# A change to a kernel

A Trainium2 kernel in raw Bass. Each change is traced through the code before it is run; then its result is given, and at the end why.

## The inputs

The reference program's inputs, by name, type and shape:

~~~text
L0_attn_x: float32 [2, 1024, 128]
L0_attn_Wq: float32 [128, 128]
L0_attn_bq: float32 [128]
L0_attn_Wk: float32 [128, 128]
L0_attn_bk: float32 [128]
L0_attn_Wv: float32 [128, 128]
L0_attn_bv: float32 [128]
L0_ffn_router_w: float32 [8, 128]
L0_ffn_w1: float32 [8, 128, 512]
L0_ffn_b1: float32 [8, 512]
L0_ffn_w2: float32 [8, 512, 128]
L0_ffn_b2: float32 [8, 128]
L0_c: float32 [2, 128]
L0_wmod: float32 [128, 768]
L1_attn_Wq: float32 [128, 1024]
L1_attn_Wk: float32 [128, 1024]
L1_attn_Wv: float32 [128, 1024]
L1_attn_Wo: float32 [1024, 128]
L1_attn_rel_emb: float32 [32, 16]
L1_ffn_wi: float32 [512, 128]
L1_ffn_bi: float32 [512]
L1_ffn_wo: float32 [128, 512]
L1_ffn_bo: float32 [128]
L1_ffn_lora_A: float32 [8, 16, 128]
L1_ffn_lora_B: float32 [8, 512, 16]
L1_ffn_gate_w: float32 [8, 128]
L1_ffn_gate_b: float32 [8]
L1_c: float32 [2, 128]
L1_wmod: float32 [128, 768]
~~~

## The kernel

This version passes the check below. Parts that the changes do not touch are left out, as marked.

~~~python
from contextlib import ExitStack
import numpy as np
import concourse.bass as bass
from concourse import mybir
F32 = mybir.dt.float32
F32R = mybir.dt.float32r
BF16 = mybir.dt.bfloat16
U32 = mybir.dt.uint32
I32 = mybir.dt.int32
ALU = mybir.AluOpType
ACT = mybir.ActivationFunctionType
AX = mybir.AxisListType
P = 128
B, S, D = 2, 1024, 128
TB = S // P
NT = B * TB
E = 8
F = 512
FC = F // P
N = B * S
CAP = -(-3 * N // (2 * E))
# ... lines 22 to 26 left out
EPS = 1e-5
# ... lines 28 to 49 left out
def build(nc, rel_hot, L0_attn_x, L0_attn_Wq, L0_attn_bq, L0_attn_Wk, L0_attn_bk, L0_attn_Wv, L0_attn_bv,
# ... lines 51 to 54 left out
    with ExitStack() as ctx:
# ... lines 56 to 64 left out
        with nc.sbuf_tensor("rows_mod", [P, NT, D], F32) as rows_mod:
            pass
        masked = sb("masked", [P, 2, 2, 512], F32R)
        with nc.sbuf_tensor("arena", [P, 8 * N], F32) as arena:
# ... lines 69 to 75 left out
        mod = sb("mod", [P, 2, B, 4, D])
        modc = sb("modc", [P, 2, 4, B])
        bst = sb("bst", [P, NT, 6])
        mv = sb("mv", [P, NT, 2])
# ... lines 80 to 83 left out
        with nc.sbuf_tensor("first", [P, 4, S], F32) as first:
            pass
        qk0 = sb("qk0", [P, 4, S], F32R)
        with nc.sbuf_tensor("probsT", [P, 2, 2, TB, P], F32) as probsT:
# ... lines 88 to 100 left out
        st = sb("st", [P, 8, NT])
        iota8 = st[:, 1, 0:E]
# ... lines 103 to 110 left out
        before = part(arena, 15876, 64).bitcast(BF16)
        ones = part(arena, 15940, 64).bitcast(BF16)
        hot1b = part(arena, 16004, 68).bitcast(BF16).rearrange("p (t e) -> p t e", e=E)
# ... lines 114 to 116 left out
        iota_c = part(arena, 16120, E)
# ... lines 118 to 137 left out
        tmp1 = tmp[:, 0:NT, :]
        rows0 = first[:, 0:2, :].rearrange("p a (t d) -> p (a t) d", d=D)
# ... lines 140 to 144 left out
        rt = V1[:, 1, 1:7, :].rearrange("p a (t e) -> p a t e", e=E)
        routers = (rt, V1[:, 0, 1:7, :].rearrange("p a (t e) -> p a t e", e=E))
# ... lines 147 to 150 left out
        zero_rows = part(arena, 11264, E * CAP)
        SC = [ps("SC0", 2 * 512), ps("SC1", 2 * 512)]
        PTW = ps("PT", 2 * 512)
        PT = [PTW[:, 0:512], PTW[:, 512:1024]]
# ... lines 155 to 157 left out
        four = [PT[0], PT[1], CX[:, :], MI[:, :]]
        vec_banks = [PT[0], SC[0][:, 0:512], PT[1], SC[1][:, 0:512]]
        four_sc = [SC[0][:, 0:512], SC[0][:, 512:1024], SC[1][:, 0:512], SC[1][:, 512:1024]]
        sems = {}
        def ev(name):
            if name not in sems:
                sems[name] = ctx.enter_context(nc.semaphore("s_" + name))
            return sems[name]
        C_B1, C_BQ, C_BK, C_BI, C_C, C_RW, C_GW, NROWS = 0, 32, 33, 34, 38, 42, 50, 58
        C_BQS = 58
        WI, LA, WO, LB = 0, 4, 5, 9
        def y_bank(k, t):
            return (MI if k == 3 and t >= 2 else CX)[:, t * P:(t + 1) * P]
        def bc_rows(ap, n):
# ... lines 172 to 177 stand in the diff
            return 2 * (k // 2) + 1 - k % 2
# ... lines 179 to 185 stand in the diff
        fill_banks = [PT[0], PT[1], four_sc[3], CX[:, :], MI[:, :], four_sc[1],
                      PT[1], four_sc[1], four_sc[3], four_sc[2], PT[1], four_sc[1]]
        order0 = list(range(TB)) + list(range(NT - 1, TB - 1, -1))
        issued0 = (0, 1, 3, 4, 2, 5, 6, 7, 8, 9, 10, 11)
# ... lines 190 to 196 left out
        def load_weights(sp, p):
            for n, w in enumerate((L1_attn_Wq, L1_attn_Wk, L1_attn_Wv)):
                sp.dma_start(wpair[:, p % 2, n, :], w[:, bass.ts(p, P)]).then_inc(ev("ld_pair"), 16)
# ... lines 200 to 204 left out
        def slots_of(u):
            return {1: second_slots, 2: third_slots}.get(u, chunk_slots)
# ... lines 207 to 221 left out
        def rows_bank(n, k):
            if n == 3 and k >= 2:
                return (MI[:, :], PT[1])[k - 2]
            if n == 2 and k >= 2:
                return MI[:, :]
            if n == 0:
                return four_sc[(0, 1, 1, 3)[k]]
            if n == 1:
                return four_sc[(3, 1, 0, 2)[k]]
            return four_sc[k]
# ... lines 232 to 248 left out
        def dve_chunk(dve, u, c):
# ... lines 250 to 254 left out
            dve.scalar_tensor_tensor(out=qk[u % 2][:, k + 1, q * CK:(q + 1) * CK], in0=chunk_bank(u, c),
                                     scalar=-1.0 if kind == "q" else 1.0,
                                     in1=qk[u % 2][:, k, q * CK:(q + 1) * CK].bitcast(F32),
                                     op0=ALU.mult, op1=ALU.subtract).then_inc(ev("low_out"), 1)
        def pool_chunk(pool, u, c):
# ... lines 260 to 269 left out
            pool.tensor_tensor(qk[u % 2][:, k + 1, at], raw_qk[:, c % 2, :], qk[u % 2][:, k, at].bitcast(F32),
                               ALU.subtract).then_inc(ev("low_out"), 1)
        def pe_chunk(pe, u, c):
# ... lines 273 to 276 left out
            if c == 0 and u == 1:
                pe.wait_ge(ev("hT_ready"), 12)
# ... lines 279 to 301 left out
        def pe_scores(pe, n):
# ... lines 303 to 307 left out
            if n == 0:
                pe.wait_ge(ev("hT_ready"), 10)
# ... lines 310 to 406 left out
        def act_turned_half(act, n):
# ... lines 408 to 410 left out
            act.copy(turned_out(n, 1)[:, 1, :, :], PT[1][:, :].rearrange("p (t q) -> p t q", t=TB)).then_inc(ev("ptB_half"), 1)
# ... lines 412 to 442 left out
        def dve_biased(dve, n, hd):
# ... lines 444 to 450 left out
            dve.tensor_tensor_reduce(soft[:, n % RING, hd, :], SC[hd][:, :], strips[:, u // B % 2, hd, i * P:i * P + S], 1.0, 3.4e38,
                                     ALU.add, ALU.min, nmax[:, j:j + 1]).then_inc(ev("nmax_done"), 1)
        def dve_turned(dve, n):
# ... lines 454 to 456 left out
            dve.tensor_copy(turned_out(n, 1)[:, 0, :, :], PT[0][:, :].rearrange("p (t q) -> p t q", t=TB)).then_inc(ev("ptB_out"), 1)
        def dve_wo(dve, g):
# ... lines 459 to 461 left out
            for hd, bank in ((1, MI[:, 0:2 * P]), (0, CX[:, 2 * P:4 * P])):
                dve.wait_ge(ev("woA_full" if hd == 0 else "woB_full"), g + 1)
                dve.tensor_tensor(wo_out[:, g % 2, hd, :, :], bank.rearrange("p (t d) -> p t d", d=D),
                                  bc_rows(rinv[:, hd, 2 * g % 8:2 * g % 8 + 2], D),
                                  ALU.mult).then_inc(ev("woA_out" if hd == 0 else "woB_out"), 1)
        def dve_slot(dve, n):
# ... lines 468 to 472 left out
            if n >= 4 and n % 2 == 0:
                g = (n - 4) // 2
                dve.wait_ge(ev("exp_done"), 4 * g + 4)
                if g >= 4:
# ... lines 477 to 483 stand in the diff
                        ins.then_inc(ev("h_ready"), 1)
            if 0 <= n < TILES:
                dve_turned(dve, n)
        def pool_add(pool, g):
# ... lines 488 to 490 left out
            pool.tensor_tensor(x[:, t0:t0 + 2, :], x[:, t0:t0 + 2, :], wo_out[:, g % 2, 1, :, :], ALU.add).then_inc(ev("x_half"), 1)
            pool.wait_ge(ev("x_half"), g + 1)
            pool.wait_ge(ev("woA_out"), g + 1)
            pool.tensor_tensor(x[:, t0:t0 + 2, :], x[:, t0:t0 + 2, :], wo_out[:, g % 2, 0, :, :], ALU.add).then_inc(ev("x_added"), 1)
# ... lines 495 to 502 left out
        def _(sp):
            sp.dma_start(x[:, tiles(0), :], L0_attn_x[0].rearrange("(t p) d -> p t d", p=P)).then_inc(ev("ld_x0"), 16)
# ... lines 505 to 515 left out
            sp.dma_start(x[:, tiles(1), :], L0_attn_x[1].rearrange("(t p) d -> p t d", p=P)).then_inc(ev("ld_x1"), 16)
# ... lines 517 to 525 left out
            sp.dma_start(slots_in[0:E * CAP, :].rearrange("(p r) d -> p (r d)", p=P), zero_rows).then_inc(ev("slots_zeroed"), 16)
# ... lines 527 to 530 left out
            sp.wait_ge(ev("scattered"), 16 * NT)
            for e in range(E):
                sp.dma_start(slot_rows[:, e * CT:(e + 1) * CT, :],
                             slots_in[e * CAP:(e + 1) * CAP, :].rearrange("(t p) d -> p t d", p=P)).then_inc(ev("slots_loaded%d" % e), 16)
            sp.wait_ge(ev("pv0"), NT)
            sp.wait_ge(ev("scores0"), NT)
# ... lines 537 to 565 left out
        def _(pool):
            steps = [0]
            def link(ins):
                steps[0] += 1
                ins.then_inc(ev("pool_step"), 1)
                pool.wait_ge(ev("pool_step"), steps[0])
            link(pool.memset(ident[:, :], 0.0))
            pool.affine_select(out=ident[:, :], in_=ident[:, :], compare_op=ALU.not_equal, fill=1.0, base=0,
                               pattern=[[-1, P]], channel_multiplier=1).then_inc(ev("consts"), 1)
            link(pool.memset(mask0, 0.0))
            pool.affine_select(out=mask0[:, S - P:S], in_=mask0[:, S - P:S], compare_op=ALU.is_ge, fill=FAR, base=0,
                               pattern=[[-1, P]], channel_multiplier=1).then_inc(ev("consts"), 1)
            link(pool.memset(before, 1.0))
            pool.affine_select(out=before, in_=before, compare_op=ALU.is_gt, fill=0.0, base=0,
                               pattern=[[1, P]], channel_multiplier=-1).then_inc(ev("consts"), 1)
            pool.memset(hot1b[:, 0, :], 0.0).then_inc(ev("consts"), 1)
            pool.memset(ones, 1.0).then_inc(ev("consts"), 1)
            pool.iota(iota8, [[1, E]], base=-E, channel_multiplier=0,
                      allow_small_or_imprecise_dtypes=True).then_inc(ev("consts"), 1)
            pool.iota(iota_n, [[P, NT]], base=E * CAP, channel_multiplier=1,
                      allow_small_or_imprecise_dtypes=True).then_inc(ev("consts"), 1)
            pool.iota(iota_c, [[CAP, E]], base=0, channel_multiplier=0,
                      allow_small_or_imprecise_dtypes=True).then_inc(ev("consts"), 1)
            pool.memset(zero_rows, 0.0).then_inc(ev("zeros"), 1)
            def gate(layer, m, scratch):
                g = mod[:, layer, :, m, :]
                up, down, pos = [scratch[:, 2 * k:2 * k + 2, :] for k in range(3)]
                pool.tensor_scalar(pos, g, 0.0, None, ALU.is_ge)
                pool.tensor_scalar(up, g, 0.25, None, ALU.max)
                link(pool.tensor_scalar(down, g, -0.25, None, ALU.min))
                link(pool.tensor_tensor(up, up, down, ALU.subtract))
                link(pool.tensor_tensor(up, up, pos, ALU.mult))
                link(pool.tensor_tensor(g, up, down, ALU.add))
            def inverse_roots(some):
                var, half, y, t = st[:, 2, some], st[:, 3, some], st[:, 5, some], st[:, 4, some]
                link(pool.tensor_scalar(y.bitcast(I32), var.bitcast(I32), -0.5, 1597463007.0, ALU.mult, ALU.add))
                link(pool.tensor_scalar(half, var, -0.5, None, ALU.mult))
                for k in range(3):
                    link(pool.tensor_tensor(t, y, y, ALU.mult))
                    link(pool.tensor_tensor(t, t, half, ALU.mult))
                    link(pool.tensor_scalar(t, t, 1.5, None, ALU.add))
                    ins = pool.tensor_tensor(y, y, t, ALU.mult)
                    if k < 2:
                        link(ins)
                ins.then_inc(ev("inverse_ready"), 1)
            def scatter(b):
                pool.wait_ge(ev("slot_numbers"), b + 1)
# ... lines 613 to 620 stand in the diff
            pool.tensor_tensor(bvg, bc_tiles(bvb, B), mod[:, 0, :, 0, :], ALU.mult).then_inc(ev("gate0_folded"), 1)
            gate(0, 3, rows_mod)
            link(pool.tensor_scalar(mod[:, 0, :, 2, :], mod[:, 0, :, 2, :], 1.0, None, ALU.add))
            pool.sem_inc(ev("mod0_ready"), 1)
            pool.wait_ge(ev("var_ready"), batches_until(1, 0))
            inverse_roots(tiles(0))
# ... lines 627 to 632 stand in the diff
            scatter(1)
            pool.wait_ge(ev("mod_copied"), 4)
            gate(1, 0, tmp[:, 24:30, :])
            pool.wait_ge(ev("ld_wo"), 16)
            for b in range(B):
                pool.tensor_tensor(wog[:, b, :, :], woall[:, :, :], bc_tiles(mod[:, 1, b, 0, :], PAIRS), ALU.mult).then_inc(ev("wog_ready"), 1)
            gate(1, 3, tmp[:, 24:30, :])
            pool.sem_inc(ev("mod1_ready"), 1)
# ... lines 641 to 646 left out
            pool.wait_ge(ev("h_ready"), 10)
            gather(1)
            for q in (2, 3):
                rows_in = tmp1[:, quarter(q), :]
                pool.wait_ge(ev("gathered%d" % q), 16 * 4)
                link(pool.tensor_tensor(rows_in, rows_in, bc_rows(st[:, 7, quarter(q)], D), ALU.mult))
                link(pool.tensor_tensor(rows_in, rows_in, bc_tiles(mod[:, 0, 1, 3, :], 4), ALU.mult))
                pool.tensor_tensor(x[:, quarter(q), :], x[:, quarter(q), :], rows_in, ALU.add).then_inc(ev("x_gathered"), 1)
            pool.wait_ge(ev("var_ready"), batches_until(2, 1))
            inverse_roots(tiles(1))
            def split_weights(w):
# ... lines 658 to 660 left out
                pool.tensor_tensor(w_parts[:, w, 1, :], full, w_parts[:, w, 0, :].bitcast(F32),
                                   ALU.subtract).then_inc(ev("ffn_w_split"), 1)
            def split_rows(k):
                pool.wait_ge(ev("hT_ready"), 12 + k + 1)
                at = slice(k * 512, (k + 1) * 512)
                link(pool.tensor_copy(h_ffn[0][:, at], hT[:, at]))
                pool.tensor_tensor(h_ffn[1][:, at], hT[:, at], h_ffn[0][:, at].bitcast(F32),
                                   ALU.subtract).then_inc(ev("ffn_h_split"), 1)
            def gate_weights():
                pool.wait_ge(ev("wT_ready"), 3)
                for b in range(B):
                    g = mod[:, 1, b, 3, :]
                    link(pool.tensor_tensor(bo_gated[:, b, :], bob, g, ALU.mult))
                    pool.tensor_tensor(bo_gated[:, b, :], bo_gated[:, b, :], bo_gated[:, b, :], ALU.add)
                    pool.tensor_tensor(wo_gated[:, b, :, :], wT[:, WO:WO + FC, :], bc_tiles(g, FC), ALU.mult).then_inc(ev("wo_gated"), 1)
            for n in range(-2, TILES + 4):
# ... lines 677 to 681 left out
                if n == TILES - 4:
                    pool.wait_ge(ev("var_ready"), batches_until(3, 0))
                    inverse_roots(tiles(0))
                if n == TILES - 2:
                    pool.wait_ge(ev("h_ready"), 14)
# ... lines 687 to 692 left out
        def _(act):
# ... lines 694 to 699 left out
            def norm_out(n, batches=(0, 1), halves=(0, 1)):
                layer, m = n // 2, 2 * (n % 2)
                if n == 0:
                    act.wait_ge(ev("modc_ready"), 2)
# ... lines 704 to 710 stand in the diff
                    act.activation(dst, rows_bank(n, k), ACT.Identity,
                                   scale=modc[:, layer, m + 1, k // 2:k // 2 + 1],
                                   bias=modc[:, layer, m, k // 2:k // 2 + 1]).then_inc(ev("hT_ready"), 1)
            def mod_out(layer):
                for b in range(B):
                    act.wait_ge(ev("mod_full"), 2 * layer + b + 1)
                    act.copy(mod[:, layer, b, :, :].rearrange("p m d -> p (m d)"),
                             four_sc[(2, 3, 1, 3)[2 * layer + b]]).then_inc(ev("mod_copied"), 1)
            def fills_out(b):
                for f, (kind, fb, half) in enumerate(fills0):
# ... lines 721 to 723 left out
                    dst = (q0T if kind == "q" else k0T)[:, b * S + half * 512:b * S + half * 512 + 512]
# ... lines 725 to 734 left out
            def turned0(j):
                act.wait_ge(ev("pt0_full"), j + 1)
                if j >= 4:
                    act.wait_ge(ev("pv0"), j - 3)
                at = (j % 4) * TB
                act.copy(tmp[:, at:at + width0(j) // P, :].rearrange("p k q -> p (k q)"),
                         PTW[:, 0:width0(j)]).then_inc(ev("pt0_out"), 1)
            norm_out(0, (0,), (0,))
            mod_out(0)
            norm_out(0, (0,), (1,))
            act.wait_ge(ev("bq_scaled"), 1)
# ... lines 746 to 757 stand in the diff
                    exp0(i)
                if i >= 5:
                    turned0(i - 2)
                if i == 14:
                    norm_out(1, (0,))
            def vec_out(k):
                act.wait_ge(ev("vec_full"), k + 1)
                act.mul(vec_sb[:, k * 512:(k + 1) * 512], vec_banks[k][0:H, :], -1.0).then_inc(ev("vec_ready"), 1)
            def exp_logits0(b):
# ... lines 767 to 774 stand in the diff
            vec_out(3)
            mod_out(1)
            for e in range(E):
                for c in range(FC):
# ... lines 779 to 781 left out
                    act.activation(gelu[:, e % 2, c, 0:CAP], four_sc[c][:, 0:CAP], ACT.Gelu,
                                   bias=cols[:, e * FC + c:e * FC + c + 1]).then_inc(ev("gelu_out"), 1)
            for k in range(2):
                act.wait_ge(ev("var_quarter"), k + 1)
                act.activation(st[:, 3, quarter(k)], st[:, 2, quarter(k)], ACT.Sqrt).then_inc(ev("root_quarter"), 1)
                if k == 0:
                    norm_out(2, (0,), (0,))
# ... lines 789 to 791 left out
            norm_out(2, (0,), (1,))
# ... lines 793 to 803 left out
            norm_out(2, (1,), (0,))
# ... lines 805 to 808 left out
            norm_out(2, (1,), (1,))
# ... lines 810 to 816 left out
            norm_out(3, (0,))
# ... lines 818 to 827 left out
            def relu_out(k, j):
                for c in range(FC):
# ... lines 830 to 833 left out
                    act.activation(act_r[:, j, c, :], four_sc[n % 4], ACT.Relu,
                                   bias=cols[:, C_BI + c:C_BI + c + 1]).then_inc(ev("relu_out"), 1)
            router_exp(2, tiles(0))
# ... lines 837 to 842 left out
            norm_out(3, (1,))
            relu_out(1, 1)
            router_exp(3, tiles(1))
# ... lines 846 to 850 left out
        def _(dve):
            steps = [0]
            def link(ins):
                steps[0] += 1
# ... lines 855 to 865 stand in the diff
                        dve.wait_ge(ev("ld_x%d" % b), 16)
                    if n == 3:
                        dve.wait_ge(ev("x_added"), GROUPS - 4 + 4 * b)
                    for t in range(b * TB, b * TB + TB):
                        ins = dve.bn_stats(bst[:, t, :], x[:, t, :])
                    link(ins)
                    norm_variance(n, b)
            def inverse_roots(some):
                var, half, y, t = st[:, 2, some], st[:, 3, some], st[:, 5, some], st[:, 4, some]
                link(ts(y.bitcast(I32), var.bitcast(I32), -0.5, 1597463007.0, ALU.mult, ALU.add))
                link(ts(half, var, -0.5, None, ALU.mult))
                for _ in range(3):
                    link(tt(t, y, y, ALU.mult))
                    link(tt(t, t, half, ALU.mult))
                    link(dve.scalar_tensor_tensor(out=y, in0=t, scalar=1.5, in1=y, op0=ALU.add, op1=ALU.mult))
            def rows_out(some, h=h):
                for t in range(some.start, some.stop):
                    ins = ts(h[:, t, :], x[:, t, :], mv[:, t, 0:1], st[:, 5, t:t + 1], ALU.subtract, ALU.mult)
                    if t % 4 == 3:
                        ins.then_inc(ev("h_ready"), 1)
            def silu():
                dve.wait_ge(ev("silu_exp"), 1)
                link(ts(siluT, siluT, 1.0, None, ALU.add))
                link(dve.reciprocal(siluT, siluT))
                tt(siluT, siluT, cols[:, C_C:C_C + 4], ALU.mult).then_inc(ev("silu_ready"), 1)
                ts(cols[:, C_BQS:C_BQS + 1], cols[:, C_BQ:C_BQ + 1], -QK_SCALE, None, ALU.mult).then_inc(ev("bq_scaled"), 1)
            def mod_columns(layer):
# ... lines 893 to 895 left out
                ts(modc[:, layer, 1:4:2, :], view[:, 1:4:2, :], 1.0, None, ALU.add).then_inc(ev("modc_ready"), 1)
            def values0(f):
                kind, b, half = fills0[f]
                t0 = b * TB + 4 * half
                dve.wait_ge(ev("gate0_folded"), 1)
                dve.wait_ge(ev("proj0_full"), issued0.index(f) + 1)
                tt(v0[:, t0:t0 + 4, :], fill_banks[f].rearrange("p (t d) -> p t d", d=D), bc_tiles(bvg[:, b, :], 4),
                   ALU.add).then_inc(ev("v0_out"), 1)
            def biased0(i):
# ... lines 905 to 908 left out
                dve.tensor_tensor_reduce(exps0[i % 4][:, 0:w], scores_bank0(i)[:, 0:w], mask0[:, S - w:S], 1.0, 3.4e38,
                                         ALU.add, ALU.min, nmax[:, i % 4:i % 4 + 1]).then_inc(ev("nmax0"), 1)
            def added0(j):
                t = order0[j]
                dve.wait_ge(ev("exp0"), j + 1)
                link(dve.reciprocal(rinv[:, 0, j % 8:j % 8 + 1], rsum[:, 0, j % 8:j % 8 + 1]))
                dve.wait_ge(ev("pv0"), j + 1)
                dve.scalar_tensor_tensor(out=x[:, t, :], in0=CX0[j % 2], scalar=rinv[:, 0, j % 8:j % 8 + 1], in1=x[:, t, :],
                                         op0=ALU.mult, op1=ALU.add).then_inc(ev("att0_out"), 1)
# ... lines 918 to 938 stand in the diff
                dve.wait_ge(ev("logits_full"), b + 1)
                link(red(st[:, 7, some], lg, AX.X, ALU.max))
                link(tt(rt[:, 0, some, :], lg, bc_rows(st[:, 7, some], E), ALU.subtract))
                dve.sem_inc(ev("logits_shifted"), 1)
# ... lines 943 to 953 stand in the diff
                dve.wait_ge(ev("ranks_full"), b + 1)
                link(tt(rt[:, 1, some, :], rt[:, 2, some, :], ranks, ALU.mult))
                link(red(st[:, 4, some], rt[:, 1, some, :], AX.X, ALU.add))
                tt(st[:, 3, some], st[:, 4, some], st[:, 5, some], ALU.is_le)
                link(tt(st[:, 6, some], st[:, 4, some], iota_n[:, some], ALU.subtract))
                link(tt(st[:, 6, some], st[:, 6, some], st[:, 3, some], ALU.mult))
                tt(slot_s[:, some], st[:, 6, some], iota_n[:, some], ALU.add).then_inc(ev("slot_numbers"), 1)
                tt(slot_g[:, some], st[:, 4, some], st[:, 5, some], ALU.min).then_inc(ev("gather_numbers"), 1)
            def slot_weights(b):
                some = tiles(b)
                dve.wait_ge(ev("router_exp"), b + 1)
                link(red(st[:, 6, some], rt[:, 3, some, :], AX.X, ALU.add))
                link(dve.reciprocal(st[:, 6, some], st[:, 6, some]))
# ... lines 967 to 978 stand in the diff
            added0(1)
            values0(8)
            values0(11)
            for i in range(4, NT):
# ... lines 983 to 992 stand in the diff
            stats0(NT - 4)
            router_choice(0)
            added0(NT - 3)
            stats0(NT - 3)
            added0(NT - 2)
            stats0(NT - 2)
# ... lines 999 to 1007 stand in the diff
            tt(rows_mod[:, tiles(1), :], rows_mod[:, tiles(1), :], bc_tiles(mod[:, 0, 1, 1, :], TB), ALU.add).then_inc(ev("rows_mod_ready"), 1)
            router_choice(1)
            slot_places(1)
            for b in range(B):
# ... lines 1012 to 1015 left out
            def norm_scaled(some):
                root, var = st[:, 3, some], st[:, 2, some]
                link(dve.reciprocal(st[:, 4, some], root))
                link(tt(st[:, 4, some], st[:, 4, some], var, ALU.mult))
                link(tt(st[:, 4, some], st[:, 4, some], root, ALU.add))
                link(ts(st[:, 4, some], st[:, 4, some], 0.5, None, ALU.mult))
                link(dve.reciprocal(st[:, 5, some], st[:, 4, some]))
                for t in range(some.start, some.stop):
                    ins = ts(h[:, t, :], x[:, t, :], mv[:, t, 0:1], st[:, 5, t:t + 1], ALU.subtract, ALU.mult)
                    if t % 4 == 3:
                        ins.then_inc(ev("h_ready"), 1)
            def router_shift(step, some, lg):
                r = routers[1]
                dve.wait_ge(ev("logits_full"), step + 1)
                dve.wait_ge(ev("ld_ffn"), 16 * 9)
                link(tt(r[:, 0, some, :], lg, bc_tiles(gbb, some.stop - some.start), ALU.add))
                link(red(st[:, 7, some], r[:, 0, some, :], AX.X, ALU.max))
                tt(r[:, 0, some, :], r[:, 0, some, :], bc_rows(st[:, 7, some], E), ALU.subtract).then_inc(ev("logits_shifted"), 1)
            def router_probs(step, some):
                r = routers[1]
                dve.wait_ge(ev("router_exp"), step + 1)
                link(red(st[:, 6, some], r[:, 1, some, :], AX.X, ALU.add))
                link(dve.reciprocal(st[:, 6, some], st[:, 6, some]))
                link(tt(r[:, 0, some, :], r[:, 1, some, :], bc_rows(st[:, 6, some], E), ALU.mult))
            def first_max(r, some, best, hot):
                n = some.stop - some.start
                link(red(st[:, best, some], r[:, 0, some, :], AX.X, ALU.max))
                link(tt(r[:, 1, some, :], r[:, 0, some, :], bc_rows(st[:, best, some], E), ALU.is_equal))
                link(tt(r[:, 1, some, :], r[:, 1, some, :], bc_tiles(iota8, n), ALU.mult))
                link(red(st[:, 6, some], r[:, 1, some, :], AX.X, ALU.min))
                link(tt(r[:, hot, some, :], bc_tiles(iota8, n), bc_rows(st[:, 6, some], E), ALU.is_equal))
            def router_choices(some):
                r = routers[1]
                first_max(r, some, 7, 2)
                link(dve.scalar_tensor_tensor(out=r[:, 0, some, :], in0=r[:, 2, some, :], scalar=-2.0, in1=r[:, 0, some, :],
                                              op0=ALU.mult, op1=ALU.add))
                first_max(r, some, 5, 3)
                tt(r[:, 3, some, :], r[:, 3, some, :], r[:, 2, some, :], ALU.subtract)
                link(tt(st[:, 7, some], st[:, 7, some], st[:, 5, some], ALU.add))
            def slots_out_of_bank(e):
                dve.wait_ge(ev("slots_turned"), e + 1)
                dve.tensor_copy(slotT[:, e * CAP:(e + 1) * CAP], (CX, MI)[e % 2][:, 0:CAP]).then_inc(ev("slotT_ready"), 1)
            for e in range(2):
                slots_out_of_bank(e)
            for e in range(E):
# ... lines 1061 to 1063 left out
                tt(slot_rows[:, e * CT:(e + 1) * CT, :], PT[e % 2][:, 0:CAP].rearrange("p (t d) -> p t d", d=D),
                   bc_tiles(b2b[:, e, :], CT), ALU.add).then_inc(ev("expert_out"), 1)
            def scaled_tile(t):
                dve.wait_ge(ev("gathered_tile%d" % t), 16)
                return dve.scalar_tensor_tensor(out=tmp1[:, t, :], in0=tmp1[:, t, :], scalar=st[:, 7, t:t + 1],
                                                in1=mod[:, 0, t // TB, 3, :], op0=ALU.mult, op1=ALU.mult)
            def added_tiles(a, b):
                link(tt(x[:, a:b, :], x[:, a:b, :], tmp1[:, a:b, :], ALU.add))
# ... lines 1072 to 1074 left out
                for t in range(a, b):
                    ins = dve.bn_aggr(mv[:, t, :], bst[:, t, :])
                link(ins)
            def quarter_variance(q):
                ts(st[:, 2, quarter(q)], mv[:, quarter(q), 1], EPS, None, ALU.add).then_inc(ev("var_quarter"), 1)
                dve.wait_ge(ev("var_quarter"), q + 1)
            def quarter_rows(q):
                dve.wait_ge(ev("root_quarter"), q + 1)
                norm_scaled(quarter(q))
# ... lines 1084 to 1104 left out
                link(ins)
            dve_slot(dve, -1)
            dve_slot(dve, 0)
            stats_gathered(2)
            dve_slot(dve, 1)
# ... lines 1110 to 1116 stand in the diff
            def spread(k):
                for j in range(2):
                    dve.tensor_copy(hot_wide[:, j, :, :].rearrange("p t (e r) -> p t e r", e=E),
                                    routers[1][:, 2 + j, 4 * k:4 * k + 4, :].unsqueeze(3).to_broadcast([P, 4, E, R])).then_inc(ev("hot_wide"), 1)
            def low_masked(k):
                dve.wait_ge(ev("low_ready"), k + 1)
                tt(lowrank[:, 1, :], MI[:, :], lowrank[:, 0, :].bitcast(F32), ALU.subtract).then_inc(ev("low_split"), 1)
                dve.wait_ge(ev("low_split"), k + 1)
                for j in range(2):
# ... lines 1126 to 1128 left out
                    tt(masked[:, j, 0, :], PT[j][:, :], lowrank[:, 0, :].bitcast(F32), ALU.mult)
                    tt(masked[:, j, 1, :], PT[j][:, :], lowrank[:, 1, :].bitcast(F32), ALU.mult).then_inc(ev("masked"), 1)
            def hidden_sums(k):
                for c in range(FC):
                    dve.wait_ge(ev("relu_out"), 8 * k + FC + c + 1)
                    tt(act_r[:, 0, c, :], act_r[:, 0, c, :], act_r[:, 1, c, :], ALU.add).then_inc(ev("hidden_sum"), 1)
            def x_biased(k):
                dve.wait_ge(ev("wo_gated"), k // 2 + 1)
                for t in range(4 * k, 4 * k + 4):
                    ins = dve.scalar_tensor_tensor(out=x[:, t, :], in0=bo_gated[:, k // 2, :], scalar=st[:, 7, t:t + 1],
                                                   in1=x[:, t, :], op0=ALU.mult, op1=ALU.add)
                link(ins)
            def y_added(k):
                dve.wait_ge(ev("y_full"), k + 1)
                for t in range(4):
                    at = 4 * k + t
                    ins = dve.scalar_tensor_tensor(out=x[:, at, :], in0=y_bank(k, t), scalar=st[:, 7, at:at + 1],
                                                   in1=x[:, at, :], op0=ALU.mult, op1=ALU.add)
                ins.then_inc(ev("y_ready"), 1)
            for n in range(4, TILES + 4):
# ... lines 1149 to 1153 left out
                if n == TILES - 4:
# ... lines 1155 to 1157 left out
                    norm_variance(3, 0)
                if n == TILES - 1:
                    router_shift(2, tiles(0), router_logits(SC[1], TB))
                if n == TILES + 1:
                    router_probs(2, tiles(0))
# ... lines 1163 to 1169 left out
            dve.wait_ge(ev("var_ready"), batches_until(3, 1))
            low_masked(1)
            inverse_roots(tiles(1))
            rows_out(tiles(1))
# ... lines 1174 to 1176 left out
            router_shift(3, tiles(1), router_logits(MI, TB))
            router_probs(3, tiles(1))
            router_choices(tiles(1))
# ... lines 1180 to 1192 left out
        def _(pe):
            mm = pe.matmul
            def keep_clock(bank, n):
                for _ in range(n):
                    mm(bank[:, 0:P], ident[:, :], ident[:, :], start=True, stop=True)
            pe.wait_ge(ev("consts"), 1)
            keep_clock(PT[0], 6)
            pe.wait_ge(ev("ld_rows"), 16 * 8)
            pe.transpose(MI[:, 0:NROWS], rows[0:NROWS, :], ident[0:NROWS, 0:NROWS]).then_inc(ev("rows_turned"), 1)
            keep_clock(PT[0], 3)
# ... lines 1203 to 1211 left out
            def mod_vectors(layer):
                for b in range(B):
                    mm(four_sc[(2, 3, 1, 3)[2 * layer + b]], siluT[:, 2 * layer + b:2 * layer + b + 1].to_broadcast([P, P]),
                       wmod[layer][:, 2 * D:6 * D], start=True, stop=True).then_inc(ev("mod_full"), 1)
            pe.wait_ge(ev("silu_ready"), 1)
# ... lines 1217 to 1228 stand in the diff
            turn_rows(0, 1)
            def fill(f):
                kind, b, half = fills0[f]
                at = b * S + half * 512
                pe.wait_ge(ev("hT_ready"), 2 * b + half + 1)
                if f == 2:
                    pe.wait_ge(ev("mod_copied"), 2)
                if f == 8:
                    pe.wait_ge(ev("hT_ready"), 4)
                if f == 6:
                    pe.wait_ge(ev("qk0_out"), 2)
                if f == 9:
                    pe.wait_ge(ev("nmax0"), 3)
                if f >= 10:
                    pe.wait_ge(ev("qk0_out"), f - 5)
                if kind == "v":
                    pe.wait_ge(ev("gate0_folded"), 1)
                    for t in range(4):
                        ins = mm(fill_banks[f][:, t * P:(t + 1) * P], hT[:, at + t * P:at + (t + 1) * P], w0v[:, b, :],
                                 start=True, stop=True)
                else:
                    ins = mm(fill_banks[f], w0T[:, "qk".index(kind), :], hT[:, at:at + 512], start=True, stop=True)
                ins.then_inc(ev("proj0_full"), 1)
            def scores0(i):
                t = order0[i]
                b, w = t // TB, width0(i)
                if i == 0:
                    pe.wait_ge(ev("mod_copied"), 2)
# ... lines 1257 to 1270 left out
            def turn0(j):
                pe.wait_ge(ev("exp0"), j + 1)
                if j >= 1:
                    pe.wait_ge(ev("pt0_out"), j)
                for t in range(width0(j) // P):
                    ins = pe.transpose(PTW[:, t * P:(t + 1) * P], exps0[j % 4][:, t * P:(t + 1) * P], ident[:, :])
                ins.then_inc(ev("pt0_full"), 1)
            def context0(j):
# ... lines 1279 to 1282 left out
                else:
                    pe.wait_ge(ev("att0_out"), j - 1)
                n = width0(j) // P
                for t in range(n):
# ... lines 1287 to 1301 stand in the diff
                    pe.wait_ge(ev("consts"), 8)
                    pe.wait_ge(ev("base_ready"), 1)
                    pe.wait_ge(ev("hot_ready"), 1)
                else:
                    pe.wait_ge(ev("att0_out"), NT)
                mm(bank, ones, base_b.unsqueeze(1).to_broadcast([P, TB, E]), start=True, stop=False, skip_group_check=True)
                for t in range(b * TB + TB):
                    if t == TB + 1:
                        pe.wait_ge(ev("hot_ready"), 2)
                    at = max(t - b * TB, 0)
                    mm(bank[:, at * E:], ones, hot1b[:, t:t + 1, :].to_broadcast([P, TB - at, E]),
                       start=False, stop=False, skip_group_check=True)
                ins = mm(bank, before, hot1b[:, b * TB + 1:b * TB + TB + 1, :].rearrange("p t e -> p (t e)"), start=False, stop=True,
                         skip_group_check=True)
                ins.then_inc(ev("ranks_full"), 1)
            for f in (0, 1, 3, 4):
                fill(f)
# ... lines 1319 to 1333 stand in the diff
            for i in range(4, NT + 3):
                if i < NT:
                    scores0(i)
                if 5 <= i < NT + 2:
                    turn0(i - 2)
                if i >= 5:
                    context0(i - 3)
                if i == 13:
                    turn_rows(1, 0)
                    turn_rows(1, 1)
                if i == 15:
                    logits0(0)
                if i == 17:
                    ranks0(0)
            def bias_columns(k):
# ... lines 1349 to 1362 stand in the diff
            bias_columns(3)
            pe.wait_ge(ev("ld_wmod1"), 16)
            pe.wait_ge(ev("hot_ready"), 2)
            pe.wait_ge(ev("logits_shifted"), 2)
# ... lines 1367 to 1369 left out
            keep_clock(PT[0], 30)
            pe.wait_ge(ev("scattered"), 16 * NT)
# ... lines 1372 to 1384 left out
            pe.wait_ge(ev("mod_copied"), 4)
            pe.wait_ge(ev("vec_ready"), 4)
            for e in range(E + 1):
                if e < E:
                    pe.wait_ge(ev("slotT_ready"), e + 1)
                    for c in range(FC):
                        if e >= 1:
                            pe.wait_ge(ev("gelu_out"), (e - 1) * FC + c + 1)
                        mm(four_sc[c][:, 0:CAP], w1[:, e, c * P:(c + 1) * P], slotT[:, e * CAP:(e + 1) * CAP],
# ... lines 1394 to 1396 left out
                if e >= 1:
# ... lines 1398 to 1401 left out
                    for t in range(CT):
                        for c in range(FC):
                            ins = mm(PT[d % 2][:, t * P:(t + 1) * P], gelu[:, d % 2, c, t * P:(t + 1) * P], w2[:, d, c, :],
# ... lines 1405 to 1407 left out
            turn_rows(2, 0)
            pe.wait_ge(ev("hT_ready"), 9)
# ... lines 1410 to 1413 left out
            pe.wait_ge(ev("hT_ready"), 10)
# ... lines 1415 to 1428 left out
            pe.wait_ge(ev("hT_ready"), 11)
# ... lines 1430 to 1440 left out
            def router_logits(b, bank):
                pe.wait_ge(ev("hT_ready"), 12 + 2 * b + 2)
# ... lines 1443 to 1445 left out
                ins.then_inc(ev("logits_full"), 1)
# ... lines 1447 to 1551 left out
~~~

## The check

Each version is built for the chip and then run in the instruction-level simulator with its race detector on. The run must end, and the outputs must be finite and agree with the reference within bounds. A version can fail by a data race, a semaphore race, a deadlock, NaN or inf, wrong values, a read of memory that it has not written, or a refusal by the build. The simulator fills memory that was never written with NaN and refuses most reads of bytes that still belong to an earlier tile.

## Change 1, to the kernel above

~~~diff
--- before.py
+++ after.py
@@ -172,6 +172,8 @@
             return ap.unsqueeze(2).to_broadcast([ap.shape[0], ap.shape[1], n])
         def bc_tiles(ap, n):
             return ap.unsqueeze(1).to_broadcast([ap.shape[0], n, ap.shape[1]])
+        def turned_place(n, k):
+            return {(1, 2): 3, (1, 3): 2}.get((n, k), k)
         def gathered_sem(t):
             return "gathered_tile%d" % t if t < TB else "gathered%d" % (t // 4)
         def reversed_block(k):
@@ -179,7 +181,7 @@
         def quarter(k):
             return slice(4 * k, 4 * k + 4)
         def batches_until(n, b):
-            return 2 * n + b + (1 if (n, b) < (2, 0) else 0)
+            return 2 * n + b + 1
         def tiles(b):
             return slice(b * TB, (b + 1) * TB)
         fills0 = [(kind, b, half) for b in range(B) for half in range(2) for kind in "qkv"]
@@ -477,7 +479,7 @@
                     dve.wait_ge(ev("woA_out"), g - 3)
                 dve.reciprocal(rinv[:, :, 2 * g % 8:2 * g % 8 + 2], rsum[:, :, 2 * g % 8:2 * g % 8 + 2]).then_inc(ev("rinv_done"), 1)
             if n == TILES - 2:
-                dve.wait_ge(ev("inverse_ready"), 3)
+                dve.wait_ge(ev("inverse_ready"), 4)
                 for t in range(TB):
                     ins = dve.tensor_scalar(h[:, t, :], x[:, t, :], mv[:, t, 0:1], st[:, 5, t:t + 1], ALU.subtract, ALU.mult)
                     if t % 4 == 3:
@@ -613,8 +615,7 @@
                 for t in range(b * TB, b * TB + TB):
                     pool.indirect_dma_start(slots_in, bass.IndirectOffsetOnAxis(ap=slot_s[:, t:t + 1], axis=0),
                                             rows_mod[:, t, :], None).then_inc(ev("scattered"), 16)
-            pool.wait_ge(ev("mod_copied"), 2)
-            gate(0, 0, rows_mod)
+            pool.wait_ge(ev("gate0_ready"), 1)
             pool.wait_ge(ev("w0T_ready"), 1)
             pool.wait_ge(ev("ld_bv"), 16)
             pool.tensor_tensor(w0v, bc_tiles(w0T[:, 2, :], B), mod[:, 0, :, 0, :], ALU.mult)
@@ -627,6 +628,12 @@
             pool.wait_ge(ev("h_ready"), 6)
             link(pool.tensor_tensor(rows_mod[:, tiles(0), :], rows0[:, tiles(0), :], bc_tiles(mod[:, 0, 0, 2, :], TB), ALU.mult))
             link(pool.tensor_tensor(rows_mod[:, tiles(0), :], rows_mod[:, tiles(0), :], bc_tiles(mod[:, 0, 0, 1, :], TB), ALU.add))
+            pool.wait_ge(ev("var_ready"), batches_until(1, 1))
+            inverse_roots(quarter(3))
+            pool.wait_ge(ev("inverse_ready"), 2)
+            for t in range(12, NT):
+                ins = pool.tensor_scalar(rows0[:, t, :], x[:, t, :], mv[:, t, 0:1], st[:, 5, t:t + 1], ALU.subtract, ALU.mult)
+            ins.then_inc(ev("rows_early"), 1)
             pool.wait_ge(ev("slots_zeroed"), 16)
             scatter(0)
             pool.wait_ge(ev("rows_mod_ready"), 1)
@@ -704,7 +711,7 @@
                 if n == 2:
                     act.wait_ge(ev("modc_ready"), 4)
                 for k in [2 * b + half for b in batches for half in halves]:
-                    act.wait_ge(ev("h_turned"), 4 * n + k + 1)
+                    act.wait_ge(ev("h_turned"), 4 * n + turned_place(n, k) + 1)
                     dst = hT[:, k * 512:(k + 1) * 512]
                     if n == 2:
                         dst = bass.AP(hT, reversed_block(k) * 512 + 511, [[N, P], [-1, 512]])
@@ -746,12 +753,12 @@
             fills_out(0)
             exp0(0)
             exp0(1)
+            turned0(0)
             exp0(2)
-            turned0(0)
+            turned0(1)
+            norm_out(0, (1,))
             exp0(3)
-            turned0(1)
             turned0(2)
-            norm_out(0, (1,))
             fills_out(1)
             for i in range(4, NT + 2):
                 if i < NT:
@@ -767,8 +774,9 @@
                 act.wait_ge(ev("logits_shifted"), b + 1)
                 act.activation(rt[:, 3, tiles(b), :], rt[:, 0, tiles(b), :], ACT.Exp).then_inc(ev("router_exp"), 1)
             vec_out(0)
+            norm_out(1, (1,), (1,))
             vec_out(1)
-            norm_out(1, (1,))
+            norm_out(1, (1,), (0,))
             exp_logits0(0)
             exp_logits0(1)
             vec_out(2)
@@ -855,11 +863,13 @@
                 ins.then_inc(ev("dve_step"), 1)
                 dve.wait_ge(ev("dve_step"), steps[0])
             tt, ts, red = dve.tensor_tensor, dve.tensor_scalar, dve.tensor_reduce
-            def norm_variance(n, b):
-                for t in range(b * TB, b * TB + TB):
+            def variance_of(some):
+                for t in range(some.start, some.stop):
                     ins = dve.bn_aggr(mv[:, t, :], bst[:, t, :])
                 link(ins)
-                ts(st[:, 2, tiles(b)], mv[:, tiles(b), 1], EPS, None, ALU.add).then_inc(ev("var_ready"), 1)
+                ts(st[:, 2, some], mv[:, some, 1], EPS, None, ALU.add).then_inc(ev("var_ready"), 1)
+            def norm_variance(n, b):
+                variance_of(tiles(b))
             def norm_stats(n, batches=(0, 1)):
                 for b in batches:
                     if n == 0:
@@ -918,21 +928,29 @@
             def stats0(j):
                 dve.wait_ge(ev("att0_out"), j + 1)
                 ins = dve.bn_stats(bst[:, order0[j], :], x[:, order0[j], :])
-                if j % TB == TB - 1:
+                if j in (7, 11, 15):
                     link(ins)
-                    norm_variance(1, j // TB)
+                    variance_of((tiles(0), quarter(3), quarter(2))[(j - 7) // 4])
             norm_stats(0, (0,))
             silu()
             dve.wait_ge(ev("var_ready"), 1)
             inverse_roots(tiles(0))
+            rows_out(quarter(0), rows0)
             mod_columns(0)
-            rows_out(quarter(0), rows0)
             rows_out(quarter(1), rows0)
             norm_stats(0, (1,))
             dve.wait_ge(ev("var_ready"), 2)
             inverse_roots(tiles(1))
             dve.wait_ge(ev("consts"), 8)
             ts(base_b, iota_c, 1.0 / P, None, ALU.mult).then_inc(ev("base_ready"), 1)
+            def first_gate():
+                g, up, down = mod[:, 0, :, 0, :], rows_mod[:, 0:2, :], rows_mod[:, 2:4, :]
+                dve.wait_ge(ev("mod_copied"), 2)
+                link(ts(down, g, -0.25, None, ALU.min))
+                link(dve.scalar_tensor_tensor(out=up, in0=g, scalar=0.25, in1=down, op0=ALU.max, op1=ALU.subtract))
+                link(dve.scalar_tensor_tensor(out=up, in0=g, scalar=0.0, in1=up, op0=ALU.is_ge, op1=ALU.mult))
+                tt(g, up, down, ALU.add).then_inc(ev("gate0_ready"), 1)
+            first_gate()
             def router_choice(b):
                 some = tiles(b)
                 lg = router_logits((PT[1], MI)[b], TB)
@@ -943,11 +961,10 @@
                 link(dve.scalar_tensor_tensor(out=rt[:, 1, some, :], in0=rt[:, 0, some, :], scalar=0.0, in1=bc_tiles(iota8, TB),
                                               op0=ALU.is_equal, op1=ALU.mult))
                 link(red(st[:, 6, some], rt[:, 1, some, :], AX.X, ALU.min))
-                link(tt(rt[:, 2, some, :], bc_tiles(iota8, TB), bc_rows(st[:, 6, some], E), ALU.is_equal))
-                dve.tensor_copy(hot1b[:, b * TB + 1:b * TB + TB + 1, :], rt[:, 2, some, :]).then_inc(ev("hot_ready"), 1)
-                link(tt(rt[:, 1, some, :], rt[:, 2, some, :], bc_tiles(iota_c, TB), ALU.mult))
-                link(red(st[:, 5, some], rt[:, 1, some, :], AX.X, ALU.add))
-                link(ts(st[:, 5, some], st[:, 5, some], float(CAP - 1), None, ALU.add))
+                tt(hot1b[:, b * TB + 1:b * TB + TB + 1, :], bc_tiles(iota8, TB), bc_rows(st[:, 6, some], E),
+                   ALU.is_equal).then_inc(ev("hot_ready"), 1)
+                tt(rt[:, 2, some, :], bc_tiles(iota8, TB), bc_rows(st[:, 6, some], E), ALU.is_equal)
+                link(ts(st[:, 5, some], st[:, 6, some], float(CAP), float(E * CAP + CAP - 1), ALU.mult, ALU.add))
             def slot_places(b):
                 some = tiles(b)
                 ranks = ((PT[1][:, 64:128], CX[:, 0:64])[b]).rearrange("p (t e) -> p t e", e=E)
@@ -967,12 +984,12 @@
                 link(tt(st[:, 7, some], st[:, 6, some], st[:, 3, some], ALU.mult))
             def router_logits(bank, n):
                 return bank[:, 0:n * E].rearrange("p (t e) -> p t e", e=E)
+            rows_out(quarter(2), rows0)
             biased0(0)
             biased0(1)
+            rows_out(quarter(3), rows0)
             biased0(2)
-            rows_out(quarter(2), rows0)
             biased0(3)
-            rows_out(quarter(3), rows0)
             values0(2)
             values0(5)
             added0(0)
@@ -983,10 +1000,12 @@
                 biased0(i)
                 if i >= 5:
                     added0(i - 3)
-                if i != 11:
+                if i not in (11, 15):
                     stats0(i - 4)
                 if i == 10:
                     stats0(7)
+                if i == 14:
+                    stats0(11)
                 if i == 12:
                     dve.wait_ge(ev("inverse_ready"), 1)
                     rows_out(tiles(0), rows0)
@@ -999,9 +1018,12 @@
             slot_places(0)
             added0(NT - 1)
             stats0(NT - 1)
-            dve.wait_ge(ev("var_ready"), batches_until(1, 1))
-            inverse_roots(tiles(1))
-            rows_out(tiles(1), rows0)
+            dve.wait_ge(ev("var_ready"), batches_until(1, 2))
+            inverse_roots(quarter(2))
+            rows_out(quarter(2), rows0)
+            dve.wait_ge(ev("rows_early"), 1)
+            dve.wait_ge(ev("h_ready"), 7)
+            dve.sem_inc(ev("h_ready"), 1)
             dve.wait_ge(ev("h_ready"), 8)
             dve.wait_ge(ev("mod0_ready"), 1)
             link(tt(rows_mod[:, tiles(1), :], rows0[:, tiles(1), :], bc_tiles(mod[:, 0, 1, 2, :], TB), ALU.mult))
@@ -1110,7 +1132,7 @@
             stats_gathered(3)
             norm_variance(2, 1)
             dve_slot(dve, 2)
-            dve.wait_ge(ev("inverse_ready"), 2)
+            dve.wait_ge(ev("inverse_ready"), 3)
             rows_out(quarter(2))
             dve_slot(dve, 3)
             rows_out(quarter(3))
@@ -1217,12 +1239,14 @@
             pe.wait_ge(ev("ld_wmod"), 16)
             mod_columns(0)
             def turn_rows(n, k):
-                pe.wait_ge(ev("h_ready"), 4 * n + k + 1)
+                if (n, k) == (1, 3):
+                    pe.wait_ge(ev("rows_early"), 1)
+                else:
+                    pe.wait_ge(ev("h_ready"), 4 * n + k + 1)
                 rows_in = rows0 if n < 2 else h
                 for t in range(4):
                     ins = pe.transpose(rows_bank(n, k)[:, t * P:(t + 1) * P], rows_in[:, 4 * k + t, :], ident[:, :])
                 ins.then_inc(ev("h_turned"), 1)
-            keep_clock(PT[0], 4)
             pe.wait_ge(ev("w0T_ready"), 1)
             turn_rows(0, 0)
             mod_vectors(0)
@@ -1287,15 +1311,18 @@
                     ins = mm(CX0[j % 2], tmp[:, (j % 4) * TB + t, :], v0[:, order0[j] // TB * TB + t, :],
                              start=(t == 0), stop=(t == n - 1))
                 ins.then_inc(ev("pv0"), 1)
-            def logits0(b):
+            def logits0(b, half=None):
                 bank = (PT[1], MI)[b]
-                pe.wait_ge(ev("hT_ready"), 4 + 2 * b + 2)
-                if b == 0:
+                pe.wait_ge(ev("hT_ready"), {None: 6, 1: 7, 0: 8}[half])
+                if half is None:
                     pe.wait_ge(ev("pt0_out"), 12)
-                for t in range(TB):
+                if half == 1:
+                    pe.wait_ge(ev("att0_out"), NT)
+                for t in range(TB) if half is None else range(4 * half, 4 * half + 4):
                     at = (b * TB + t) * P
                     ins = mm(bank[:, t * E:(t + 1) * E], hT[:, at:at + P], cols[:, C_RW:C_RW + E], start=True, stop=True)
-                ins.then_inc(ev("logits_full"), 1)
+                if half != 1:
+                    ins.then_inc(ev("logits_full"), 1)
             def ranks0(b):
                 bank = (PT[1][:, 64:128], CX[:, 0:64])[b]
                 if b == 0:
@@ -1319,15 +1346,15 @@
             for i in range(3):
                 scores0(i)
             turn0(0)
+            fill(2)
             scores0(3)
+            fill(5)
             turn0(1)
-            fill(2)
-            fill(5)
             context0(0)
-            turn0(2)
             pe.wait_ge(ev("v0_out"), 2)
             turn_rows(0, 2)
             turn_rows(0, 3)
+            turn0(2)
             context0(1)
             for f in range(6, 12):
                 fill(f)
@@ -1349,14 +1376,14 @@
                 mm(vec_banks[k][0:H, :], rel_sb, hot_sb[:, k * 512:(k + 1) * 512], start=True, stop=True).then_inc(ev("vec_full"), 1)
             pe.wait_ge(ev("ld_rel"), 32)
             bias_columns(0)
+            turn_rows(1, 3)
             bias_columns(1)
-            keep_clock(four_sc[3], 16)
+            logits0(1, 1)
+            keep_clock(four_sc[3], 6)
             pe.wait_ge(ev("vec_ready"), 2)
             turn_rows(1, 2)
-            keep_clock(four_sc[3], 5)
-            turn_rows(1, 3)
             keep_clock(four_sc[3], 6)
-            logits0(1)
+            logits0(1, 0)
             ranks0(1)
             pe.wait_ge(ev("slot_numbers"), 1)
             bias_columns(2)
~~~

### Trace

1. Hunks in order.
 - `turned_place` is new: (1,2)→3, (1,3)→2.
 - `batches_until` becomes 2n+b+1 everywhere. The DVE wait at TILES-2 goes to `inverse_ready` 4.
 - Pool drops its wait on `mod_copied` and `gate(0, 0, rows_mod)`, and waits on `gate0_ready`.
 - Pool adds `inverse_roots(quarter(3))` and four row instructions into `rows0`, incrementing `rows_early`.
 - `norm_out` indexes `h_turned` through `turned_place`. ACT reorders exp0/turned0/norm_out(0,(1,)) and splits norm_out(1,(1,)) in two.
 - DVE gains `variance_of`, three variance steps in `stats0`, an earlier `rows_out(quarter(0))`, `first_gate`, a shorter `router_choice`, earlier rows for quarters 2 and 3, and a `sem_inc` on `h_ready`. A later wait goes from 2 to 3.
 - PE changes `turn_rows`, splits `logits0`, reorders fill(2), fill(5), turn0(1), turn0(2), moves turn_rows(1,3) and trims `keep_clock`.

2. `var_ready` counts. Layer step 0 gives 2. `stats0(7)` gives 3, `stats0(11)` 4, `stats0(15)` 5. `order0[8:12]` is 15,14,13,12, so `(j - 7) // 4` = 1 selects quarter(3); the last four are 11..8, quarter(2). The waits are batches_until(1,0)=3, (1,1)=4, (1,2)=5. Step 2 batch 0 uses `quarter_variance`, which increments `var_quarter` instead; norm_variance(2,1) therefore makes 6, and batches_until(2,1)=6. Step 3 makes 7 and 8, equal to (3,0) and (3,1). Every printed count agrees.

3. Is each `stats0(j)` called once, after its row? i=4..9 give j=0..5; i=10 gives 6 and 7; 11 is skipped; 12, 13 give 8, 9; 14 gives 10 and 11; 15 is skipped; then NT-4=12 and onward. At i=14 `added0(11)` has just been issued on DVE, and `stats0(11)` waits `att0_out` 12. Nothing later on DVE is needed for that count.

4. `inverse_ready`: Pool tiles(0) gives 1, quarter(3) 2, step 2 gives 3, TILES-4 gives 4. The consumers ask 1, 2, 3, 4. All increments come from Pool in order, so no other increment can meet a wait.

5. Pool's early rows. The reads are `x[:, 12..15]`, `mv` and `st[:,5]`. The x tiles were finished at `att0_out` 12, the aggregates were linked before the `ts` that raises `var_ready` to 4, and `st[:,5,12:16]` is covered by `pool.wait_ge(ev("inverse_ready"), 2)`. The increment sits on the last of four writes. Each core runs its own share in strict FIFO and completion joins all eight cores, as the Trainium skill's GPSIMD Engine Reference states, so the count covers the first three writes.

6. Do Pool's scratch rows meet DVE's? Pool touches `st` rows 2..5, columns 12..15. In that time DVE runs `router_choice(0)` and `slot_places(0)` on columns 0..7 and `inverse_roots(quarter(2))` on 8..11. `router_choice(1)` writes `st[:,5,tiles(1)]` only after `dve.wait_ge(ev("rows_early"), 1)`. The bytes are disjoint or ordered.

7. Does Pool overwrite live bytes of `rows0`? The older quarter(3) contents were read by turn_rows(0,3), which PE issued before the context that leads to `att0_out` 12. `first` shares its place with `qk0`, and the definitions of q0T and k0T are left out. Whether batch-1 queries lie in that half cannot be settled from printed lines; this stays a residual doubt.

8. `h_ready`: 4 from step 0, tiles(0) brings 6, `rows_out(quarter(2))` 7. DVE waits 7 before `dve.sem_inc(ev("h_ready"), 1)`, so the sequencer increment cannot pass the row write, and 8 means all rows, `rows_early` having been waited first. PE asks 7 for turn_rows(1,2) and `rows_early` for (1,3). Later waits at 10 and 14 keep their totals.

9. `h_turned` in step 1: PE turns k=0,1 (5,6), then k=3 (7), then k=2 (8). ACT asks 4+2+1=7 for k=3 and 4+3+1=8 for k=2. Banks: k=3 is four_sc[2], k=2 is four_sc[0]. bias_columns(1) writes four_sc[0], and `pe.wait_ge(ev("vec_ready"), 2)` precedes turn_rows(1,2). bias_columns(3) writes four_sc[2] only after `logits0` has required `hT_ready` 7. Scores in four_sc[2] were read before the last context, which needs the last exp0. The banks hold.

10. Tail deadlock. ACT: vec_out(0), k=3, vec_out(1), k=2. PE: bias 0, turn 3, bias 1, logits half 1 (needs `hT_ready` 7, which needs only vec_out(0) and turn 3), `vec_ready` 2, turn 2, logits half 0 (needs 8). There is no cycle. Half 1 writes MI columns 32..63 from hT block 3, after `att0_out` NT. Half 0 raises `logits_full` to 2; PE completes matmuls in program order, so both halves are covered.

11. `first_gate`: up = max(g,.25) − min(g,−.25), times (g≥0), plus down, equal to the removed gate. Each dependent step is linked. Pool's next use of `rows_mod[:,0:6]` and its reads of the gated `mod` come after `gate0_ready`. DVE blocks on `mod_copied` 2, which needs norm_out(0,(0,),(0,)), itself needing `modc_ready` and quarter(0), both issued by DVE beforehand; PE's turn_rows(0,0) and mod_vectors(0) need no later DVE work that is printed. The moved `rows_out(quarter(0))` cannot starve `mod_columns`.

12. Router arithmetic: `iota8` is e−8, so st6·384+3072+383 = 384e+383, the old value. `hot1b` now gets exact 0/1 in bf16. `rt[:,2]` has no increment, but the following `ts` is linked on the same FIFO, so slot_places reads finished bytes.

13. Early reorder. PE: scores 0..2, turn 0, fill 2, scores 3, fill 5, turn 1, context 0, `v0_out` 2, turn_rows(0,2),(0,3), turn 2, context 1. ACT: exp 0, 1, turned 0, exp 2, turned 1, norm_out, exp 3, turned 2. turn0(1) needs `pt0_out` 1, already reachable; `v0_out` 2 needs fills 2 and 5 and biased0(3), whose scores precede; norm_out needs the turns that follow; turn0(2) needs exp0 3 and `pt0_out` 2, both before norm_out on ACT. `issued0` still lists 2 then 5. No cycle.

14. Do the earlier fills hit a score bank? fill(2) is four_sc[3] and fill(5) is four_sc[1]. Their previous guard through turn0(1) on exp0 2 is now weaker. `scores_bank0` is left out. The first four widths fit one bank, and fill(9) on four_sc[2] waiting `nmax0` 3 suggests lower halves for early scores; this supports safety without proving it. fill(5) waits `hT_ready` 2, releasing rows_bank(0,1), and fill(2) waits `mod_copied` 2.

15. Weighing: all counts, waits and values that are printed agree. The riskiest new access is Pool's write of `rows0` tiles 12..15, ordered towards its readers by `rows_early`; the hidden aliases of step 7 and the banks of step 14 are the remaining exposure. The forecast is that the version passes.

Verdict before the run: it passes the check (chance of passing: 79 in 100).

### Result

The version passed the check. It also gave the right result on a Trainium2 chip.

## Why change 1 passed

A near version failed with a semaphore race:

~~~text
SemaphoreRace: PE (I-6514) waits for semaphore $145 s_h_ready >= 7, which can be met by DVE (I-3880) (incremented it to 7) and also by DVE (I-3882) (incremented it to 8): on hardware the wait may pass after either.
~~~

From that version to this one:

~~~diff
--- before.py
+++ after.py
@@ -1023,4 +1023,5 @@
             rows_out(quarter(2), rows0)
             dve.wait_ge(ev("rows_early"), 1)
+            dve.wait_ge(ev("h_ready"), 7)
             dve.sem_inc(ev("h_ready"), 1)
             dve.wait_ge(ev("h_ready"), 8)
~~~

The easiest place to break is the count on `h_ready`. DVE's `rows_out(quarter(2), rows0)` raises it to 7 through an increment attached to a row instruction. Straight after, a bare `dve.sem_inc(ev("h_ready"), 1)` raises it to 8, standing in for the quarter that Pool wrote. PE uses 7 to mean that quarter(2) is written: `turn_rows(1, 2)` waits for 4·1+2+1 = 7.

The near version lacked `dve.wait_ge(ev("h_ready"), 7)`. Its `dve.wait_ge(ev("rows_early"), 1)` orders Pool's rows only; nothing held the bare increment behind DVE's own row writes. The message says so: the PE wait for 7 can be met by I-3880 or I-3882. Likely I-3880 is the last row instruction of the quarter, I-3882 the `sem_inc`, and the PE wait the one in `turn_rows(1, 2)`.

The rule shown by the message is that a wait must not be reachable by an increment that it did not count and that is ordered neither after the wait nor after the increments that it counted. The Trainium skill's PSUM page gives the ground: a sequencer-only instruction waits for earlier ones to be dispatched, not completed. An early increment could let PE transpose unfinished rows of `rows0`.

With the added wait, 7 can come only from the finished row instruction, and 8 follows it. That version passed, and gave the right result on a chip.

The trace in hindsight. Step 8 decided the case. It read "DVE waits 7 before `dve.sem_inc(ev("h_ready"), 1)`, so the sequencer increment cannot pass the row write", which is the protection whose absence failed. Its counts recompute: 4 after layer step 0, 6 after tiles(0), 7 after quarter(2), 8 after the bare increment. Step 15 nevertheless ranked Pool's write of `rows0` as the riskiest access.

Step 7 rested on the left-out definitions of q0T and k0T. Step 14 rested on the left-out `scores_bank0` and on a guess at the first widths; step 9's remark on scores in four_sc[2] leans on the same bank map. The pass settles these doubts for the simulator's checks, and the chip run gave the right result; neither prints the missing lines.

To carry over. When a bare `sem_inc` follows an engine instruction that increments the same semaphore, check that the issuing engine first has a wait or an explicit drain that covers that instruction, or that the bare increment is ordered after every wait for the lower value. Without any such order a wait for the lower value can pass on the bare increment.
